# A change to a kernel

A Trainium2 kernel in raw Bass. Each change is traced through the code before it is run; then its result is given, and at the end why.

## The inputs

From the reference program:

~~~python
kernel_name = 'mk_conv_seq_d1_conv_nchw256_1f5c59'
~~~

The reference program's inputs, by name, type and shape:

~~~text
x: float32 [16, 256, 128, 128]
L0_conv_w_in: float32 [16, 256]
L0_conv_w_out: float32 [256, 16]
~~~

## The kernel

This version passes the check below.

~~~python
from contextlib import ExitStack
import itertools
import math
import numpy as np
import concourse.bass as bass
from concourse import mybir
ALU = mybir.AluOpType
ACT = mybir.ActivationFunctionType
AX_X = mybir.AxisListType.X
F32 = mybir.dt.float32
BF16 = mybir.dt.bfloat16
FP8 = mybir.dt.float8e4
U32 = mybir.dt.uint32
P = 128
B, C, H, W = 16, 256, 128, 128
M = 16
NK = C // P
ROWS = 8
TILES = H // ROWS
SLOTS = 23
SPARE = SLOTS - TILES
GROUPS = 4
MG = M // GROUPS
HW_ = W // 2 + 1
NBINS = 180
BAND = 32
BANDS = P // BAND
PARTS = 3
AHEAD = 2
WARM_BEFORE = {10: 8, 11: 12, 12: 14, 13: 16, 14: 18, 15: 18}
PAIRS = 2 * TILES
BLOCKS = 4
BLOCK_TILES = TILES // BLOCKS
BROWS = H // BLOCKS
CHUNK = 4
ROWS_AT = {0: (1, 0), 1: (1, 1), 4: (2, 0), 5: (2, 1), 8: (3, 0), 9: (3, 1)}
ORDER = [(t + i, k) for t in range(0, TILES, 2) for k in range(NK) for i in range(2)]
ADDED = {pair: n + 1 for n, pair in enumerate(ORDER)}
FIRST_STORES = 6
NEEDED = max(ADDED[t, k] for t in range(TILES - SPARE) for k in range(NK))
HIGH_RATIO, ALPHA, BETA = 0.3, 1.2, 0.8
NEAR2 = 15.0 ** 2
FAR2 = 165.0 ** 2
GAIN_STEP = (ALPHA - BETA) / 2
GAIN_BASE = BETA / GAIN_STEP
REACH = -NEAR2 * FAR2
NOT_A_PEAK = 2.0 ** -8
def spectrum_tables():
    kh = np.arange(H)
    kw = np.arange(HW_)
    wrap = lambda k: (k + 64) % 128 - 64
    y = np.stack([wrap(kh)[:, None] + 0 * kw, wrap(-kh)[:, None] + 0 * kw])
    x = np.stack([wrap(kw) + 0 * kh[:, None], wrap(-kw) + 0 * kh[:, None]])
    f = np.float32
    theta64 = np.arctan2(y.astype(np.float64), x.astype(np.float64))
    theta = (np.degrees(theta64 + math.pi) - 0.5).astype(f)
    high = np.sqrt((y * y + x * x).astype(f)) > f(HIGH_RATIO * 64)
    degrees = np.round(np.degrees(theta64 + math.pi) % 180.0, 9) % 180.0
    bins = np.clip(np.ceil(degrees) - 1, 0, NBINS - 1).astype(np.int64)
    bins = (bins + NBINS // 2) % NBINS
    bins[0][~high[0]] = -1
    bins[1][~high[1] | (x[0] == 0) | (x[0] == -64)] = -1
    assert abs(ALPHA - 1 - (1 - BETA)) < 1e-12
    reach = np.where(high[0], REACH, np.array([-1e30, 1e30])[:, None, None]).astype(f)
    to_columns = lambda a: np.ascontiguousarray(a.transpose(1, 0, 2))
    return to_columns(theta), to_columns(bins.astype(f)), to_columns(reach)
def column_tiers():
    bins = spectrum_tables()[1]
    tiers = []
    for first, end in itertools.pairwise((0, 20, 31, 42, 53, HW_)):
        reached = bins[:, :, first:end]
        reached = reached[reached >= 0]
        lo, hi = (0, NBINS) if first == 0 else (int(reached.min()), int(reached.max()) + 1)
        tiers.append((first, end, lo, hi))
    return tiers
def row_order():
    h = np.arange(H // 2).reshape(BLOCKS // 2, 2, BANDS, CHUNK)
    return h.transpose(0, 3, 2, 1).reshape(-1)
def transform_tables():
    n = np.arange(P)
    turn = 2 * math.pi / P
    cos = np.cos(turn * (np.outer(n, n) % P))
    sin = np.sin(turn * (np.outer(n, n) % P))
    fold_cos = np.cos(turn * (n[:64, None] + 0.5) * n)
    fold_sin = np.sin(turn * (n[:64, None] + 0.5) * n)
    re_rows = np.concatenate([2 * cos[1:64], cos[0:1]]) / P
    im_rows = np.concatenate([cos[64:65], -2 * sin[1:64]]) / P
    tables = {
        "cos_sin_cos_w": np.concatenate([cos[:, :HW_], -sin[:, :HW_], -cos[:, :HW_]], axis=1) / P,
        "fold": np.concatenate([fold_cos, fold_sin]),
        "back_h": np.concatenate([fold_cos.T[:, row_order()], fold_sin.T[:, row_order()]], axis=1),
        "back_w": GAIN_STEP * np.concatenate([re_rows, im_rows]),
        "sine_back_w": GAIN_STEP * np.concatenate([im_rows[1:], im_rows[0:1], -re_rows[63:], -re_rows[:63]]),
        "late_sine_back_w": -GAIN_STEP * np.concatenate([im_rows[1:], im_rows[0:1], -re_rows[63:], -re_rows[:63]]),
        "ident": np.eye(P),
        "gather": ((n % BAND < PARTS) * (1.0 / M / 4))[:, None],
    }
    ends = np.cumsum([a.shape[1] for a in tables.values()])
    places = {name: slice(int(end) - a.shape[1], int(end)) for (name, a), end in zip(tables.items(), ends)}
    return np.concatenate(list(tables.values()), axis=1).astype(np.float32), places
def spectral_filter(nc, x, w_in_t, w_out_t, mats, theta, bins, bin_numbers, reach, out):
    tiers = column_tiers()
    onehot_len = sum((end - first) * (hi - lo) for first, end, lo, hi in tiers)
    x_tiles = x.rearrange("b (k p) (t r) w -> b t p k (r w)", k=NK, r=ROWS)
    out_tiles = out.rearrange("b (k p) (t r) w -> b t p k (r w)", k=NK, r=ROWS)
    with ExitStack() as ctx:
        def sb(name, shape, dt=F32):
            return ctx.enter_context(nc.sbuf_tensor(name, shape, dt))
        def sem(name):
            return ctx.enter_context(nc.semaphore(name))
        xs = sb("x_slots", [P, SLOTS, NK, ROWS * W])
        mats_sb = sb("mats_sb", [P, mats.shape[1]])
        w_in_sb = sb("w_in_sb", [P, NK, BAND])
        w_out_sb = sb("w_out_sb", [P, 2, C])
        theta_sb = sb("theta_sb", [P, 2, HW_])
        onehot_sb = sb("onehot_sb", [P, onehot_len], FP8)
        first_bins = sb("first_column_bins", [P, NBINS], BF16)
        by_tier, at = [], 0
        free_slots = xs[:, TILES:SLOTS].rearrange("p s k n -> p (s k n)")
        neg_onehot = free_slots.bitcast(BF16)[:, 0:onehot_len]
        for first, end, lo, hi in tiers:
            n = (end - first) * (hi - lo)
            by_tier.append([a[:, at:at + n].rearrange("p (k b) -> p k b", k=end - first)
                            for a in (onehot_sb[:], neg_onehot)])
            at += n
        tables_at = (SPARE - 1) * NK * ROWS * W
        bins_sb = free_slots[:, tables_at:tables_at + 2 * HW_].rearrange("p (s k) -> p s k", s=2)
        numbers_sb = free_slots[:, tables_at + 256:tables_at + 256 + NBINS]
        reach_sb = sb("reach_sb", [P, 2, HW_])
        image = sb("image", [P, 2 * M * HW_])
        xt = image[:, 32:32 + M * H].rearrange("p (m h) -> p m h", m=M)
        half_done = image[:].rearrange("p (m c k) -> p m c k", m=M, c=2)
        late_rows = sb("late_rows", [P, M, ROWS])
        spectrum = sb("spectrum", [P, M, 2 * HW_])
        pc = sb("projected", [P, 2 * W])
        energy = pc[:, 0:NBINS]
        GW = MG * HW_
        room = sb("room", [P, 2 * 512])
        y_sb = [room[:, 512 * s:512 * s + 512] for s in range(2)]
        parts = sb("magnitude_parts", [P, PARTS * HW_ + BAND - PARTS], BF16)
        small = sb("small", [P, 4])
        top = sb("top", [P, 8])
        top_at = sb("top_at", [P, 8], U32)
        matrix = {name: mats_sb[:, columns] for name, columns in transform_tables()[1].items()}
        turned = spectrum[:].rearrange("p m k -> p (m k)")[:, 0:H * M]
        by_mode = turned.rearrange("p (h m) -> p m h", m=M)
        turned_rows = turned.rearrange("p (d b i n) -> p d b i n", d=2, b=BLOCKS // 2, i=CHUNK)
        squares = [image[:, g * 2 * GW:(g + 1) * 2 * GW].rearrange("p (c n) -> p c n", c=2) for g in range(GROUPS)]
        roots = [squares[g][:, 0] for g in range(GROUPS)]
        rest = room[:, 0:HW_]
        es = room[:, 68:250]
        level = room[:, 252:432]
        mask = room[:, 436:616]
        vals = room[:, 620:800]
        dist = room[:, 0:260].rearrange("p (n s k) -> p n s k", n=2, s=2)
        near = room[:, 264:394].rearrange("p (s k) -> p s k", s=2)
        inside = room[:, 396:526].rearrange("p (s k) -> p s k", s=2)
        gain = room[:, 528:528 + HW_]
        ps = ctx.enter_context(nc.psum_tensor("ps", [P, 8, 512], F32))
        expanded = [ps[:, 2 * n:2 * n + 2, :] for n in range(3)]
        pj = ps[:, 6, 0:2 * W]
        tr = ps[:, 6, 2 * W:4 * W].rearrange("p (r n) -> p r n", r=2)
        yp = ps[:, 7, :].rearrange("p (i n) -> p i n", i=CHUNK)
        half = [ps[:, 2 * g:2 * g + 2, 0:GW] for g in range(GROUPS)]
        back_h = [ps[:, g, :].rearrange("p (m n) -> p m n", m=MG) for g in range(GROUPS)]
        spec = [ps[:, 2 * g:2 * g + 2, 0:GW].rearrange("p c (m k) -> p c m k", m=MG) for g in range(GROUPS)]
        mag_sums = ps[:, 0, 0:HW_]
        e_bands = ps[:, 2, 0:NBINS]
        es_ps = ps[:, 1, 0:NBINS]
        tables_in = sem("tables_in")
        cleared = sem("cleared")
        x_loaded = [sem(f"x_loaded{s}") for s in range(SLOTS)]
        slot_free = [sem(f"slot_free{s}") for s in range(SLOTS)]
        projected = sem("projected_ready")
        pc_copied = sem("projected_copied")
        transposed = sem("transposed")
        xt_written = sem("projected_t_written")
        y_ready = sem("y_ready")
        y_copied = sem("y_copied")
        ex_ready = sem("expanded_ready")
        added = sem("added")
        folded = sem("folded")
        u_ready = sem("u_ready")
        u_copied = sem("u_copied")
        z_ready = sem("z_ready")
        z_copied = sem("z_copied")
        squared = sem("squared")
        squares_added = sem("squares_added")
        rooted = sem("rooted")
        modes_summed = sem("modes_summed")
        parts_ready = sem("parts_ready")
        energy_ready = sem("energy_ready")
        energy_copied = sem("energy_copied")
        bcast_ready = sem("bcast_ready")
        gained = sem("gained")
        v_ready = sem("v_ready")
        v_copied = sem("v_copied")
        vec = sem("vector_step")
        N_TABLES = 6 + 2 * BANDS
        class Batch:
            def __init__(self, number):
                self.number = number
            def at(self, per_batch, n):
                return per_batch * self.number + n
            def slot(self, t):
                return (TILES * self.number + t) % SLOTS
            def loads(self, t):
                return (TILES * self.number + t) // SLOTS + 1
            def freed(self, t):
                slot = self.slot(t)
                uses = (TILES * self.number + t) // SLOTS
                return 16 * (NK * uses + (1 if slot >= TILES else 0))
            def before(self):
                return Batch(self.number - 1)
        def batches(step):
            for number in range(B):
                step(Batch(number))
        block = ctx.enter_context(nc.Block())
        @block.sync
        def _(sp):
            sp.wait_ge(cleared, 2)
            sp.dma_start(w_in_sb[:, :, 0:M], w_in_t.rearrange("(k p) m -> p k m", k=NK)).then_inc(tables_in, 16)
            sp.dma_start(mats_sb[:], mats).then_inc(tables_in, 16)
            def load(b, t):
                slot = b.slot(t)
                if b.freed(t) > 0:
                    sp.wait_ge(slot_free[slot], b.freed(t))
                sp.dma_start(xs[:, slot], x_tiles[b.number, t]).then_inc(x_loaded[slot], 16)
            def store(b, n):
                t, k = ORDER[n]
                slot = b.slot(t)
                sp.wait_ge(added, b.at(PAIRS, n + 1))
                sp.dma_start(out_tiles[b.number, t][:, k], xs[:, slot, k]).then_inc(slot_free[slot], 16)
            def step(b):
                issued = 0
                for t in range(TILES):
                    if b.number > 0 and t >= SPARE:
                        due = min(FIRST_STORES + NK * (t - SPARE), NEEDED)
                        for n in range(issued, due):
                            store(b.before(), n)
                        issued = due
                    load(b, t)
                    if b.number == 0 and t == 0:
                        for n in range(2 * BANDS):
                            sp.dma_start(w_out_sb[M * n:M * n + M, n % 2, :], w_out_t).then_inc(tables_in, 16)
                        sp.dma_start(theta_sb[:], theta).then_inc(tables_in, 16)
                        sp.dma_start(bins_sb, bins).then_inc(tables_in, 16)
                        sp.dma_start(numbers_sb, bin_numbers).then_inc(tables_in, 16)
                        sp.dma_start(reach_sb[:], reach).then_inc(tables_in, 16)
                if b.number > 0:
                    for n in range(issued, PAIRS):
                        store(b.before(), n)
            batches(step)
            for n in range(PAIRS):
                store(Batch(B - 1), n)
            for slot in range(SLOTS):
                total = len(range(slot, B * TILES, SLOTS))
                sp.wait_ge(slot_free[slot], 16 * (NK * total + (1 if slot >= TILES else 0)))
        @block.tensor
        def _(pe):
            idle = matrix["ident"].bitcast(BF16)
            def project(b, t):
                pe.wait_ge(x_loaded[b.slot(t)], b.loads(t) * 16)
                if t >= 1:
                    pe.wait_ge(xt_written, b.at(TILES, t))
                for k in range(NK):
                    for j in range(BANDS):
                        rows = j if t < TILES // 2 else BANDS - 1 - j
                        mm = nc.tensor.matmul(pj[BAND * j:BAND * j + BAND, :], w_in_sb[:, k, :],
                                              xs[:, b.slot(t), k, 2 * W * rows:2 * W * rows + 2 * W],
                                              start=(k == 0), stop=(k == NK - 1),
                                              tile_position=(0, BAND * j), skip_group_check=True)
                mm.then_inc(projected, 1)
            def turn_tile(b, t):
                pe.wait_ge(pc_copied, b.at(TILES, t + 1))
                for r in range(2):
                    to = r if t < TILES // 2 else 1 - r
                    mm = nc.tensor.transpose(tr[:, to, :], pc[:, W * r:W * r + W], matrix["ident"])
                mm.then_inc(transposed, 1)
            def keep_warm(products, bank=7):
                for _ in range(products):
                    nc.tensor.matmul(ps[:, bank, 0:C], idle[:, 0:P], idle, start=True, stop=True,
                                     skip_group_check=True)
            def filter_rows(b, block, part):
                if part == 0:
                    if block == 0:
                        pe.wait_ge(v_copied, b.at(GROUPS, GROUPS))
                    else:
                        pe.wait_ge(y_copied, b.at(BLOCKS, block))
                late = block >= BLOCKS // 2
                half_block = BLOCKS - 1 - block if late else block
                for i in range(CHUNK // 2 * part, CHUNK // 2 * part + CHUNK // 2):
                    rows = CHUNK - 1 - i if late else i
                    for sine in range(2):
                        table = matrix["back_w" if not sine else "late_sine_back_w" if late else "sine_back_w"]
                        mm = nc.tensor.matmul(yp[:, i, :], turned_rows[:, sine, half_block, rows, :], table,
                                              start=(sine == 0), stop=(sine == 1), skip_group_check=True)
                if part == 1:
                    mm.then_inc(y_ready, 1)
            def expand(b, s):
                block = ORDER[2 * s][0] // BLOCK_TILES
                pe.wait_ge(y_copied, b.at(BLOCKS, block + 1))
                if s > 0:
                    pe.wait_ge(added, b.at(PAIRS, 2 * s - 1))
                for n in (2 * s, 2 * s + 1):
                    t, k = ORDER[n]
                    for i in range(2):
                        chunk = 2 * (t % BLOCK_TILES) + i
                        stands = 2 * BANDS - 1 - chunk if block >= BLOCKS // 2 else chunk
                        g, e = stands % BANDS, stands // BANDS
                        rows = slice(BAND * g, BAND * g + BAND)
                        mm = nc.tensor.matmul(expanded[n % 3][:, i, :], w_out_sb[rows, e, P * k:P * k + P],
                                              y_sb[block % 2][rows, :], start=True, stop=True,
                                              tile_position=(BAND * g, 0), skip_group_check=True)
                    mm.then_inc(ex_ready, 1)
            def stream(old, new):
                if old:
                    keep_warm(10, 5)
                    filter_rows(old, 0, 0)
                    filter_rows(old, 0, 1)
                    keep_warm(5, 5)
                ahead = AHEAD if old else 0
                for s in range(TILES + 1 if new else TILES):
                    if old and s < TILES:
                        expand(old, s)
                    if new and ahead <= s - 1:
                        turn_tile(new, s - 1)
                    if old and s in ROWS_AT:
                        filter_rows(old, *ROWS_AT[s])
                    if new and ahead <= s < TILES:
                        if s in WARM_BEFORE:
                            if old:
                                pe.wait_ge(y_copied, old.at(BLOCKS, BLOCKS))
                            keep_warm(WARM_BEFORE[s])
                        project(new, s)
                if new:
                    keep_warm(4)
            def transform(b):
                pe.wait_ge(folded, b.at(TILES // 2, TILES // 2))
                if b.number > 0:
                    pe.wait_ge(added, b.at(PAIRS, 0))
                for g in range(GROUPS):
                    for m in range(MG):
                        place = slice(2 * HW_ * (m % 2), 2 * HW_ * (m % 2) + 2 * HW_)
                        for d in range(2):
                            table = matrix["cos_sin_cos_w"][:, HW_ * d:HW_ * d + 2 * HW_]
                            mm = nc.tensor.matmul(half[g][64 * d:64 * d + 64, m // 2, place],
                                                  xt[:, MG * g + m, 64 * d:64 * d + 64], table,
                                                  start=True, stop=True, tile_position=(0, 64 * d),
                                                  skip_group_check=True)
                    mm.then_inc(u_ready, 1)
                for g in range(GROUPS):
                    pe.wait_ge(u_copied, b.at(GROUPS, g + 1))
                    for c in range(2):
                        mm = nc.tensor.matmul(spec[g][:, c], matrix["fold"], half_done[:, MG * g:MG * g + MG, c, :],
                                              start=True, stop=True, skip_group_check=True)
                    mm.then_inc(z_ready, 1)
            def sum_modes(b):
                pe.wait_ge(z_copied, b.at(2 * GROUPS, 2))
                for g in range(GROUPS):
                    pe.wait_ge(rooted, b.at(GROUPS, g + 1))
                    for m in range(MG):
                        mm = nc.tensor.matmul(mag_sums, matrix["ident"], roots[g][:, HW_ * m:HW_ * m + HW_],
                                              start=(g == 0 and m == 0), stop=(g == GROUPS - 1 and m == MG - 1),
                                              skip_group_check=True)
                    mm.then_inc(modes_summed, 1)
            def sum_bins(b):
                if b.number == 0:
                    pe.wait_ge(slot_free[SLOTS - 1], 16)
                pe.wait_ge(parts_ready, b.at(1, 1))
                columns = [(first + i, lo, hi, table[:, i]) for (first, end, lo, hi), (table, _) in
                           zip(tiers, by_tier) for i in range(end - first)]
                for k, lo, hi, counts in columns:
                    j = k % BANDS
                    mm = nc.tensor.matmul(e_bands[BAND * j:BAND * j + BAND, lo:hi],
                                          parts[:, PARTS * k:PARTS * k + BAND],
                                          counts if k else first_bins[:],
                                          start=(k < BANDS), stop=(k >= HW_ - BANDS),
                                          tile_position=(0, BAND * j), skip_group_check=True)
                mm.then_inc(energy_ready, 1)
                keep_warm(3, 3)
                pe.wait_ge(energy_copied, b.at(2, 2))
                everywhere = matrix["gather"].to_broadcast([P, P])
                for n, shift in enumerate((0, 0, 1, -1)):
                    to = slice(max(shift, 0), NBINS + min(shift, 0))
                    of = slice(max(-shift, 0), NBINS + min(-shift, 0))
                    mm = nc.tensor.matmul(es_ps[:, to], everywhere, energy[:, of],
                                          start=(n == 0), stop=(n == 3), skip_group_check=True)
                mm.then_inc(bcast_ready, 1)
                pe.wait_ge(z_copied, b.at(2 * GROUPS, 2 * GROUPS))
            def back(b):
                for g in range(GROUPS):
                    pe.wait_ge(gained, b.at(GROUPS, g + 1))
                    for m in range(MG):
                        mm = nc.tensor.matmul(back_h[g][:, m, :], spectrum[:, MG * g + m, 1:1 + P], matrix["back_h"],
                                              start=True, stop=True, skip_group_check=True)
                    mm.then_inc(v_ready, 1)
            def step(b):
                if b.number > 0:
                    for t in range(AHEAD):
                        project(b, t)
                        keep_warm(4)
                        turn_tile(b, t)
                        keep_warm(6)
                    keep_warm(2)
                    back(b.before())
                stream(b.before() if b.number > 0 else None, b)
                transform(b)
                sum_modes(b)
                keep_warm(6, 1)
                sum_bins(b)
            pe.wait_ge(cleared, 2)
            pe.wait_ge(tables_in, 16 * N_TABLES)
            batches(step)
            back(Batch(B - 1))
            stream(Batch(B - 1), None)
        @block.scalar
        def _(act):
            def copy_projected(b, t):
                act.wait_ge(projected, b.at(TILES, t + 1))
                nc.scalar.copy(pc[:], pj).then_inc(pc_copied, 1)
            def write_turned(b, t):
                act.wait_ge(transposed, b.at(TILES, t + 1))
                if t > TILES // 2:
                    act.wait_ge(folded, b.at(TILES // 2, t - TILES // 2))
                to = xt[:, :, ROWS * t:ROWS * t + ROWS] if t < TILES // 2 else late_rows[:]
                rows = to.rearrange("p m (j r) -> p r j m", r=2)
                src = tr.rearrange("p r (j m) -> p r j m", j=BANDS)[:, :, :, 0:M]
                nc.scalar.copy(rows, src).then_inc(xt_written, 1)
            def copy_rows(b, block):
                act.wait_ge(y_ready, b.at(BLOCKS, block + 1))
                if block >= 2:
                    act.wait_ge(ex_ready, b.at(PAIRS, 2 * BLOCK_TILES * (block - 1)))
                nc.scalar.copy(y_sb[block % 2].rearrange("p (i n) -> p i n", i=CHUNK), yp).then_inc(y_copied, 1)
            def stream(old, new):
                if old:
                    copy_rows(old, 0)
                ahead = AHEAD if old else 0
                for s in range(TILES + 1 if new else TILES):
                    if new and ahead <= s - 1:
                        write_turned(new, s - 1)
                    if old and s in ROWS_AT and ROWS_AT[s][1] == 1:
                        copy_rows(old, ROWS_AT[s][0])
                    if new and ahead <= s < TILES:
                        copy_projected(new, s)
            def transform(b):
                for g in range(GROUPS):
                    act.wait_ge(u_ready, b.at(GROUPS, g + 1))
                    to = half_done[:, MG * g:MG * g + MG].rearrange("p (i m) c k -> p i (m c k)", i=2)
                    nc.scalar.copy(to, half[g]).then_inc(u_copied, 1)
                def square(g):
                    act.wait_ge(z_ready, b.at(GROUPS, g + 1))
                    for c in (1, 0):
                        nc.scalar.activation(squares[g][:, c].rearrange("p (m k) -> p m k", m=MG),
                                             spec[g][:, c], ACT.Square).then_inc(squared, 1)
                def root(g):
                    act.wait_ge(squares_added, b.at(GROUPS, g + 1))
                    nc.scalar.activation(roots[g], squares[g][:, 0], ACT.Sqrt).then_inc(rooted, 1)
                square(0)
                square(1)
                for g in range(2, GROUPS):
                    root(g - 2)
                    square(g)
                root(GROUPS - 2)
                root(GROUPS - 1)
            def copy_energy(b):
                act.wait_ge(energy_ready, b.at(1, 1))
                n = NBINS // 2
                nc.scalar.copy(energy[:, 0:n], e_bands[:, n:NBINS]).then_inc(energy_copied, 1)
                nc.scalar.copy(energy[:, n:NBINS], e_bands[:, 0:n]).then_inc(energy_copied, 1)
            def back(b):
                act.wait_ge(v_ready, b.at(GROUPS, GROUPS))
                for g in range(2):
                    nc.scalar.copy(by_mode[:, MG * g:MG * g + MG, :], back_h[g]).then_inc(v_copied, 1)
            def step(b):
                if b.number > 0:
                    for t in range(AHEAD):
                        copy_projected(b, t)
                        write_turned(b, t)
                    back(b.before())
                stream(b.before() if b.number > 0 else None, b)
                transform(b)
                copy_energy(b)
            nc.scalar.preload_act_table(ACT.Sqrt)
            batches(step)
            back(Batch(B - 1))
            stream(Batch(B - 1), None)
        @block.vector
        def _(dve):
            nc.vector.memset(w_in_sb[:], 0.0).then_inc(cleared, 1)
            nc.vector.memset(w_out_sb[:], 0.0).then_inc(cleared, 1)
            nc.vector.memset(parts[:], 0.0).then_inc(vec, 1)
            nc.vector.memset(small[:], 0.0).then_inc(vec, 1)
            dve.wait_ge(vec, 2)
            dve.wait_ge(tables_in, 16 * N_TABLES)
            for (first, end, lo, hi), (k_bins, neg_bins) in zip(tiers, by_tier):
                shape = [P, end - first, hi - lo]
                numbers = numbers_sb[:, None, lo:hi].to_broadcast(shape)
                for s, to in enumerate((k_bins, neg_bins)):
                    nc.vector.tensor_tensor(to, numbers, bins_sb[:, s, first:end, None].to_broadcast(shape),
                                            ALU.is_equal, saturate=False).then_inc(vec, 1)
            first_only = 2 + 2 * len(tiers)
            dve.wait_ge(vec, first_only)
            nc.vector.tensor_tensor(onehot_sb[:], onehot_sb[:], neg_onehot,
                                    ALU.add, saturate=False).then_inc(vec, 1)
            SETUP = first_only + 1
            dve.wait_ge(vec, SETUP)
            for i in range(SPARE):
                some = slice(NBINS * i // SPARE, NBINS * (i + 1) // SPARE)
                nc.vector.tensor_copy(first_bins[:, some], onehot_sb[:, some]).then_inc(slot_free[TILES + i], 16)
            STEPS = 22
            def stream(old, new):
                def fold(t):
                    dve.wait_ge(xt_written, new.at(TILES, t + 1))
                    h = ROWS * (TILES - 1 - t)
                    upper = xt[:, :, h:h + ROWS]
                    nc.vector.tensor_tensor(xt[:, :, 64 + h:64 + h + ROWS], upper, late_rows[:], ALU.subtract)
                    nc.vector.tensor_tensor(upper, upper, late_rows[:], ALU.add).then_inc(folded, 1)
                def add(n):
                    dve.wait_ge(ex_ready, old.at(PAIRS, n + 1))
                    t, k = ORDER[n]
                    rows = xs[:, old.slot(t), k, :].rearrange("p (i n) -> p i n", i=2)
                    nc.vector.tensor_tensor(rows, expanded[n % 3], rows, ALU.add).then_inc(added, 1)
                for s in range(TILES + 1 if new else TILES):
                    if old and s < TILES:
                        add(2 * s)
                        add(2 * s + 1)
                    if new and TILES // 2 <= s - 1:
                        fold(s - 1)
            def copy_spectrum(g):
                for c in range(2):
                    nc.vector.tensor_copy(spectrum[:, MG * g:MG * g + MG, HW_ * c:HW_ * c + HW_],
                                          spec[g][:, c]).then_inc(z_copied, 1)
            def transform(b):
                def add_squares(g):
                    dve.wait_ge(squared, b.at(2 * GROUPS, 2 * g + 2))
                    nc.vector.tensor_tensor(squares[g][:, 0], squares[g][:, 0], squares[g][:, 1],
                                            ALU.add).then_inc(squares_added, 1)
                for g in range(GROUPS):
                    add_squares(g)
                    if g < GROUPS - 2:
                        copy_spectrum(g)
            def direct(b):
                taken = [0]
                def note(ins):
                    taken[0] += 1
                    ins.then_inc(vec, 1)
                def settle():
                    dve.wait_ge(vec, b.at(STEPS, SETUP + taken[0]))
                def link(ins):
                    note(ins)
                    settle()
                dve.wait_ge(modes_summed, b.at(GROUPS, GROUPS))
                part = parts[:, 0:PARTS * HW_].rearrange("p (k i) -> p i k", i=PARTS)
                link(nc.vector.tensor_copy(part[:, 0], mag_sums))
                link(nc.vector.tensor_tensor(rest, mag_sums, part[:, 0], ALU.subtract))
                link(nc.vector.tensor_copy(part[:, 1], rest))
                nc.vector.tensor_tensor(part[:, 2], rest, part[:, 1], ALU.subtract).then_inc(parts_ready, 1)
                for g in range(GROUPS - 2, GROUPS):
                    copy_spectrum(g)
                dve.wait_ge(bcast_ready, b.at(1, 1))
                note(nc.vector.tensor_copy(es[:, 0:1], es_ps[:, NBINS - 1:NBINS]))
                note(nc.vector.tensor_copy(es[:, 181:182], es_ps[:, 0:1]))
                link(nc.vector.tensor_tensor_reduce(out=es[:, 1:181], in0=es_ps,
                                                    in1=small[:, 3:4].to_broadcast([P, NBINS]), scale=1.0,
                                                    scalar=0.0, op0=ALU.add, op1=ALU.add, accum_out=small[:, 0:1]))
                note(nc.vector.tensor_scalar(small[:, 1:2], small[:, 0:1], 1.0 / NBINS, None, ALU.mult))
                link(nc.vector.tensor_tensor(level, es[:, 0:180], es[:, 2:182], ALU.max))
                link(nc.vector.scalar_tensor_tensor(out=mask, in0=level, scalar=small[:, 1:2], in1=es[:, 1:181],
                                                    op0=ALU.max, op1=ALU.is_lt))
                link(nc.vector.scalar_tensor_tensor(out=vals, in0=mask, scalar=NOT_A_PEAK, in1=es[:, 1:181],
                                                    op0=ALU.max, op1=ALU.mult))
                link(nc.vector.max(top[:], vals))
                note(nc.vector.tensor_scalar(small[:, 2:3], top[:, 1:2], small[:, 1:2], -1e30, ALU.is_le, ALU.mult))
                link(nc.vector.max_index(top_at[:], top[:], vals))
                note(nc.vector.tensor_scalar(dist[:, 0], theta_sb[:], top_at[:, 0:1], None, ALU.subtract))
                link(nc.vector.tensor_scalar(dist[:, 1], theta_sb[:], top_at[:, 1:2], None, ALU.subtract))
                link(nc.vector.tensor_tensor(dist, dist, dist, ALU.mult))
                link(nc.vector.scalar_tensor_tensor(out=dist, in0=dist, scalar=NEAR2 + FAR2, in1=dist,
                                                    op0=ALU.subtract, op1=ALU.mult))
                link(nc.vector.scalar_tensor_tensor(out=near, in0=dist[:, 1], scalar=small[:, 2:3], in1=dist[:, 0],
                                                    op0=ALU.add, op1=ALU.max))
                link(nc.vector.tensor_tensor(inside, near, reach_sb[:], ALU.is_ge))
                link(nc.vector.scalar_tensor_tensor(out=gain, in0=inside[:, 0], scalar=GAIN_BASE, in1=inside[:, 1],
                                                    op0=ALU.add, op1=ALU.add))
                ends = spectrum[:].rearrange("p m (c k) -> p m c k", c=2)[:, :, :, 0:HW_:HW_ - 1]
                note(nc.vector.tensor_tensor(ends, ends,
                                             gain[:, None, None, 0:HW_:HW_ - 1].to_broadcast([P, M, 2, 2]), ALU.mult))
                ends_scaled = taken[0]
                re_0, re_64, im_0, im_64 = (spectrum[:, :, k] for k in (0, HW_ - 1, HW_, 2 * HW_ - 1))
                for g in range(GROUPS):
                    modes = slice(MG * g, MG * g + MG)
                    between = spectrum[:, modes, :].rearrange("p m (c k) -> p m c k", c=2)[:, :, :, 1:HW_ - 1]
                    ins = nc.vector.tensor_tensor(between, between,
                                                  gain[:, None, None, 1:HW_ - 1].to_broadcast([P, MG, 2, HW_ - 2]),
                                                  ALU.mult)
                    if g > 0:
                        ins.then_inc(gained, 1)
                    else:
                        dve.wait_ge(vec, b.at(STEPS, SETUP + ends_scaled))
                        link(nc.vector.tensor_tensor(im_0, im_0, re_64, ALU.add))
                        nc.vector.tensor_tensor(re_64, re_0, im_64, ALU.subtract).then_inc(gained, 1)
                assert taken[0] == STEPS, taken[0]
                dve.wait_ge(v_ready, b.at(GROUPS, GROUPS))
                for g in range(2, GROUPS):
                    nc.vector.tensor_copy(by_mode[:, MG * g:MG * g + MG, :], back_h[g]).then_inc(v_copied, 1)
            def step(b):
                stream(b.before() if b.number > 0 else None, b)
                transform(b)
                direct(b)
            batches(step)
            stream(Batch(B - 1), None)
_INS = ["x", "w_in_t", "w_out_t", "mats", "theta", "bins", "bin_numbers", "reach"]
def kernel(x, L0_conv_w_in, L0_conv_w_out):
    import concourse.bacc as bacc
    from concourse.bass_utils import run_bass_kernel_spmd
    theta, bins, reach = spectrum_tables()
    bin_numbers = np.tile(np.arange(NBINS, dtype=np.float32), (P, 1))
    arrays = dict(zip(_INS, [
        np.ascontiguousarray(x), np.ascontiguousarray(np.asarray(L0_conv_w_in).T),
        np.ascontiguousarray(np.asarray(L0_conv_w_out).T), transform_tables()[0], theta, bins, bin_numbers,
        reach,
    ]))
    nc = bacc.Bacc("TRN2", target_bir_lowering=False, num_devices=1, dynamic_dma_scratch_size=1024)
    args = [nc.dram_tensor(f"in_{n}", a.shape, mybir.dt.from_np(a.dtype), kind="ExternalInput").ap()
            for n, a in arrays.items()]
    out = nc.dram_tensor("out_0", (B, C, H, W), F32, kind="ExternalOutput").ap()
    spectral_filter(nc, *args, out)
    r = run_bass_kernel_spmd(nc, [{f"in_{n}": a for n, a in arrays.items()}], core_ids=[0])
    return r.results[0]["out_0"]
~~~

## The check

Each version is built for the chip and then run in the instruction-level simulator with its race detector on. The run must end, and the outputs must be finite and agree with the reference within bounds. A version can fail by a data race, a semaphore race, a deadlock, NaN or inf, wrong values, a read of memory that it has not written, or a refusal by the build. The simulator fills memory that was never written with NaN and refuses most reads of bytes that still belong to an earlier tile.

## Change 1, to the kernel above

~~~diff
--- before.py
+++ after.py
@@ -29,12 +29,12 @@
 AHEAD = 2
 WARM_BEFORE = {10: 8, 11: 12, 12: 14, 13: 16, 14: 18, 15: 18}
 PAIRS = 2 * TILES
-BLOCKS = 4
+BLOCKS = 8
 BLOCK_TILES = TILES // BLOCKS
 BROWS = H // BLOCKS
-CHUNK = 4
-ROWS_AT = {0: (1, 0), 1: (1, 1), 4: (2, 0), 5: (2, 1), 8: (3, 0), 9: (3, 1)}
-ORDER = [(t + i, k) for t in range(0, TILES, 2) for k in range(NK) for i in range(2)]
+CHUNK = 2
+ROWS_AT = {BLOCK_TILES * (block - 1): block for block in range(1, BLOCKS)}
+ORDER = [(t, k) for t in range(TILES) for k in range(NK)]
 ADDED = {pair: n + 1 for n, pair in enumerate(ORDER)}
 FIRST_STORES = 6
 NEEDED = max(ADDED[t, k] for t in range(TILES - SPARE) for k in range(NK))
@@ -136,7 +136,7 @@
         energy = pc[:, 0:NBINS]
         GW = MG * HW_
         room = sb("room", [P, 2 * 512])
-        y_sb = [room[:, 512 * s:512 * s + 512] for s in range(2)]
+        y_sb = [room[:, 256 * s:256 * s + 256] for s in range(4)]
         parts = sb("magnitude_parts", [P, PARTS * HW_ + BAND - PARTS], BF16)
         small = sb("small", [P, 4])
         top = sb("top", [P, 8])
@@ -160,7 +160,7 @@
         expanded = [ps[:, 2 * n:2 * n + 2, :] for n in range(3)]
         pj = ps[:, 6, 0:2 * W]
         tr = ps[:, 6, 2 * W:4 * W].rearrange("p (r n) -> p r n", r=2)
-        yp = ps[:, 7, :].rearrange("p (i n) -> p i n", i=CHUNK)
+        yp = ps[:, 7, 0:CHUNK * W].rearrange("p (i n) -> p i n", i=CHUNK)
         half = [ps[:, 2 * g:2 * g + 2, 0:GW] for g in range(GROUPS)]
         back_h = [ps[:, g, :].rearrange("p (m n) -> p m n", m=MG) for g in range(GROUPS)]
         spec = [ps[:, 2 * g:2 * g + 2, 0:GW].rearrange("p c (m k) -> p c m k", m=MG) for g in range(GROUPS)]
@@ -281,43 +281,44 @@
                 for _ in range(products):
                     nc.tensor.matmul(ps[:, bank, 0:C], idle[:, 0:P], idle, start=True, stop=True,
                                      skip_group_check=True)
-            def filter_rows(b, block, part):
-                if part == 0:
-                    if block == 0:
-                        pe.wait_ge(v_copied, b.at(GROUPS, GROUPS))
-                    else:
-                        pe.wait_ge(y_copied, b.at(BLOCKS, block))
+            def filter_rows(b, block):
+                if block == 0:
+                    pe.wait_ge(v_copied, b.at(GROUPS, GROUPS))
+                else:
+                    pe.wait_ge(y_copied, b.at(BLOCKS, block))
                 late = block >= BLOCKS // 2
                 half_block = BLOCKS - 1 - block if late else block
-                for i in range(CHUNK // 2 * part, CHUNK // 2 * part + CHUNK // 2):
+                for i in range(CHUNK):
                     rows = CHUNK - 1 - i if late else i
                     for sine in range(2):
                         table = matrix["back_w" if not sine else "late_sine_back_w" if late else "sine_back_w"]
                         mm = nc.tensor.matmul(yp[:, i, :], turned_rows[:, sine, half_block, rows, :], table,
                                               start=(sine == 0), stop=(sine == 1), skip_group_check=True)
-                if part == 1:
-                    mm.then_inc(y_ready, 1)
-            def expand(b, s):
-                block = ORDER[2 * s][0] // BLOCK_TILES
+                mm.then_inc(y_ready, 1)
+            def expand(b, t):
+                block = t // BLOCK_TILES
                 pe.wait_ge(y_copied, b.at(BLOCKS, block + 1))
-                if s > 0:
-                    pe.wait_ge(added, b.at(PAIRS, 2 * s - 1))
-                for n in (2 * s, 2 * s + 1):
-                    t, k = ORDER[n]
-                    for i in range(2):
-                        chunk = 2 * (t % BLOCK_TILES) + i
-                        stands = 2 * BANDS - 1 - chunk if block >= BLOCKS // 2 else chunk
-                        g, e = stands % BANDS, stands // BANDS
-                        rows = slice(BAND * g, BAND * g + BAND)
-                        mm = nc.tensor.matmul(expanded[n % 3][:, i, :], w_out_sb[rows, e, P * k:P * k + P],
-                                              y_sb[block % 2][rows, :], start=True, stop=True,
-                                              tile_position=(BAND * g, 0), skip_group_check=True)
-                    mm.then_inc(ex_ready, 1)
+                if t > 0:
+                    pe.wait_ge(added, b.at(PAIRS, NK * t - 1))
+                for turn in range(2):
+                    for k in range(NK):
+                        for bank in range(2):
+                            part = 2 * bank + (turn + k) % 2
+                            chunk = BANDS * (t % BLOCK_TILES) + part
+                            stands = 2 * BANDS - 1 - chunk if block >= BLOCKS // 2 else chunk
+                            g, e = stands % BANDS, stands // BANDS
+                            rows = slice(BAND * g, BAND * g + BAND)
+                            columns = slice(256 * (part % 2), 256 * (part % 2) + 256)
+                            mm = nc.tensor.matmul(expanded[(NK * t + k) % 3][:, bank, columns],
+                                                  w_out_sb[rows, e, P * k:P * k + P], y_sb[block % 4][rows, :],
+                                                  start=True, stop=True, tile_position=(BAND * g, 0),
+                                                  skip_group_check=True)
+                        if turn == 1:
+                            mm.then_inc(ex_ready, 1)
             def stream(old, new):
                 if old:
                     keep_warm(10, 5)
-                    filter_rows(old, 0, 0)
-                    filter_rows(old, 0, 1)
+                    filter_rows(old, 0)
                     keep_warm(5, 5)
                 ahead = AHEAD if old else 0
                 for s in range(TILES + 1 if new else TILES):
@@ -326,7 +327,7 @@
                     if new and ahead <= s - 1:
                         turn_tile(new, s - 1)
                     if old and s in ROWS_AT:
-                        filter_rows(old, *ROWS_AT[s])
+                        filter_rows(old, ROWS_AT[s])
                     if new and ahead <= s < TILES:
                         if s in WARM_BEFORE:
                             if old:
@@ -429,9 +430,9 @@
                 nc.scalar.copy(rows, src).then_inc(xt_written, 1)
             def copy_rows(b, block):
                 act.wait_ge(y_ready, b.at(BLOCKS, block + 1))
-                if block >= 2:
-                    act.wait_ge(ex_ready, b.at(PAIRS, 2 * BLOCK_TILES * (block - 1)))
-                nc.scalar.copy(y_sb[block % 2].rearrange("p (i n) -> p i n", i=CHUNK), yp).then_inc(y_copied, 1)
+                if block >= 4:
+                    act.wait_ge(ex_ready, b.at(PAIRS, NK * BLOCK_TILES * (block - 3)))
+                nc.scalar.copy(y_sb[block % 4].rearrange("p (i n) -> p i n", i=CHUNK), yp).then_inc(y_copied, 1)
             def stream(old, new):
                 if old:
                     copy_rows(old, 0)
@@ -439,8 +440,8 @@
                 for s in range(TILES + 1 if new else TILES):
                     if new and ahead <= s - 1:
                         write_turned(new, s - 1)
-                    if old and s in ROWS_AT and ROWS_AT[s][1] == 1:
-                        copy_rows(old, ROWS_AT[s][0])
+                    if old and s in ROWS_AT:
+                        copy_rows(old, ROWS_AT[s])
                     if new and ahead <= s < TILES:
                         copy_projected(new, s)
             def transform(b):
~~~

### Trace

1. The hunks in order.
 - Constants: `BLOCKS` 4→8, so `BLOCK_TILES` 2 and `BROWS` 16. `CHUNK` becomes 2. `ROWS_AT` becomes `{BLOCK_TILES*(block-1): block}`. `ORDER` becomes plain (t, k).
 - `y_sb`: four buffers of 256 columns in `room` instead of two of 512.
 - `yp`: bank 7, columns 0:256.
 - `filter_rows`: no parts, one `y_ready` per block.
 - `expand`: per tile t, four 256-column parts per channel half, in two turns, into `expanded` banks 0-5; waits on `y_copied` and `added`.
 - PE `stream`: calls `filter_rows(old, ROWS_AT[s])`.
 - ACT `copy_rows`: `y_sb[block % 4]`, `ex_ready` wait from block 4 on.
 - ACT `stream`: one `copy_rows` per `ROWS_AT` entry.

2. Row order. `row_order` reshapes 64 rows to (4, 2, 4, 2), so h = 16·block + 8e + 2g + i, emitted as (block, i, g, e). `turned_rows` splits 2048 columns as d=2, b=4, i=2, n=128, with n = 32g + 16e + m. Each lhsT is thus [128, 128], and `yp[:, i, :]` is 128 columns. Band g holds e=0 in its first 16 partitions and e=1 in the rest, matching `w_out_sb[M * n:M * n + M, n % 2, :]`. The layout agrees.

3. Late blocks. Row 127−h lies in block 7−hb at offset 15−(8e+2g+i), which is chunk 7−(4e+g), row 1−i. The code has `half_block = BLOCKS - 1 - block`, `stands = 2 * BANDS - 1 - chunk` = 7−chunk, and `rows = CHUNK - 1 - i`. These match. A tile's part p covers flat columns 256p to 256p+255; bank p//2 and columns 256·(p%2) put it there, as the unchanged `add` reads it.

4. Do the `expanded` buffers rotate safely? Tile t writes n = 2t and 2t+1. Buffer (2t+1)%3 was last read by add n = 2t−2, which requires added ≥ 2t−1. The wait is `NK * t - 1` = 2t−1. For t=1 it is 1, and for t=15 it is 29. This closes for both turns, since the wait precedes them all.

5. Do different row tiles collide in one bank? For t=0 the order is: k0 parts 0, 2; k1 parts 1, 3; then k0 parts 1, 3; k1 parts 0, 2. Bank 0 receives part 0 from row tile 0, and three matmuls later part 1 from row tile 32. The Trainium skill's PSUM page says that writes from different row tiles into one bank × quadrant can collide and that software must order them. No semaphore stands between these two. The second one uses row tile 32, which the k1 part 1 matmul of equal length has just occupied. The TensorE page says matmuls start and end in program order, so part 0 has ended before that k1 matmul ends, and the second bank-0 write is held behind it by its row group. The order rests on array occupancy; whether the detector accepts that cannot be read from the code. It stays a possible fault, no more.

6. `start=True` in the second turn clears the written bits of part 0's columns in the same bank. Each part is a single start/stop product with nothing accumulated later, and the bits are cleared without touching the data. The values survive.

7. Are the `y_sb` buffers reused safely? Block 4 overwrites buffer 0, and its wait is ex_ready ≥ 4·(4−3) = 4, the four pairs of tiles 0 and 1. Block 7 waits for 16, which covers block 3. Four buffers fill exactly the 1024 columns of `room`. The `gain` and `dist` reads on the vector engine precede `gained`, then `v_ready`, `v_copied` and `y_ready`, so the first copy is ordered. Later vector writes to `room` follow the wait for the last `ex_ready`.

8. Stores and slots. With (t, k) order, `NEEDED` covers tiles 0-8 and is 18. For load t=7, due is 6, tile 0 needs 2. For t=15, due is min(22, 18) = 18. Tile t−7 needs 2(t−6) stores against 6+2(t−7), which is enough everywhere up to the cap of 18, the exact need at t=15.

9. The schedule of filtered blocks. `ROWS_AT` is {0:1, 2:2, 4:3, 6:4, 8:5, 10:6, 12:7}. Block b is expanded from s=2b, two steps after its filtering, so the `y_copied` wait in `expand` is satisfiable: at s=2 it needs 2, and block 1 was filtered at s=0; at s=14 it needs 8, filtered at s=12.

10. Other waits on `y_copied` in `stream`. After the filtering comes `if s in WARM_BEFORE: if old: pe.wait_ge(y_copied, old.at(BLOCKS, BLOCKS))`. `WARM_BEFORE` is unchanged, with first key 10. Formerly the last filtering was at s=9, so all four copies could arrive before s=10. Can the wait now be met at s=10?

11. Take batch 1, old = batch 0. The threshold is 8·0+8 = 8. Before that wait at s=10 the PE has issued `filter_rows` for blocks 0 to 6 (block 6 in this same step), so `y_ready` reaches 7. ACT's `copy_rows(old, 7)` waits for y_ready ≥ 8, so `y_copied` stops at 7. The eighth `y_ready` comes only from `filter_rows(old, 7)` at s=12 on this PE stream, behind the wait.

12. Could anything else raise `y_copied`? `copy_rows` is its only incrementer, and the next batch's copies come later. The condition `new and ahead <= s < TILES` holds for s=10 in batch 1, and `old` is truthy, so the wait is issued. The PE stops; ACT stops for lack of `projected`, the vector engine for `ex_ready` or `xt_written`, and SP for `added`. Batch 0 alone skips it, having no `old`.

13. Weighing. The arithmetic, buffers and store order hold. The row-tile sharing of a bank in step 5 is met earlier, at the first `expand`, but is ordered by the row groups and is only possible. The wait for 8 with 7 obtainable is certain on every schedule, so the forecast is a deadlock in batch 1 at s=10.

Verdict before the run: it deadlocks (chance of passing: 2 in 100).

### Result

The version failed with a data race.

~~~text
PsumBankConflict: PSUM bank conflict (core 0): PE WRITE(ps) and the earlier PE WRITE(ps) both use PSUM bank 0, partitions 0-31, and nothing orders them: the earlier instruction is PE instruction #462 and engine PE is only synchronized with PE instructions through #456. PSUM collision: two Tensor Engine matmuls from different row tiles (stationary operands at SBUF partitions 0 and 32, tiling mode 32x128) write the same PSUM bank quadrant (partitions 0-127 and 0-127) without ordering. The PE array runs different row tiles of one tiling mode concurrently; on trn2 this is NRT error 1004 (PSUM_COLLISION) at 4 or more fp32 columns per matmul and silently wrong sums at 1-2 columns.
Prior Instruction I-2147 :  PE Matmult wait:S[y_copied]>=1 out=[dt.float32@ps_set:[[4096, 128], [1, 256]]] in=[dt.float32@room_set:[[1024, 32], [1, 256]], dt.float32@w_out_sb_set:[[512, 32], [1, 128]]] start_tensor_calc=True stop_tensor_calc=True tile_size=(32, 128) tile_position=(0, 0) 
Current Instruction I-2151 :  PE Matmult out=[dt.float32@ps_set+256:[[4096, 128], [1, 256]]] in=[dt.float32@room_set+32768:[[1024, 32], [1, 256]], dt.float32@w_out_sb_set+16384:[[512, 32], [1, 128]]] start_tensor_calc=True stop_tensor_calc=True tile_size=(32, 128) tile_position=(32, 0) 
~~~

## Trying a fix

Step 5 names this: I-2147 (row tile 0) and I-2151 (row tile 32) write bank 0, synchronized only through #456. Array occupancy is no ordering; each bank needs one row tile, so neighbouring chunks should share a band. Steps 10-12's `y_copied` wait must count only filtered blocks.

~~~diff
--- before.py
+++ after.py
@@ -75,6 +75,6 @@
     return tiers
 def row_order():
-    h = np.arange(H // 2).reshape(BLOCKS // 2, 2, BANDS, CHUNK)
-    return h.transpose(0, 3, 2, 1).reshape(-1)
+    h = np.arange(H // 2).reshape(BLOCKS // 2, BANDS, 2, CHUNK)
+    return h.transpose(0, 3, 1, 2).reshape(-1)
 def transform_tables():
     n = np.arange(P)
@@ -307,5 +307,5 @@
                             chunk = BANDS * (t % BLOCK_TILES) + part
                             stands = 2 * BANDS - 1 - chunk if block >= BLOCKS // 2 else chunk
-                            g, e = stands % BANDS, stands // BANDS
+                            g, e = stands // 2, stands % 2
                             rows = slice(BAND * g, BAND * g + BAND)
                             columns = slice(256 * (part % 2), 256 * (part % 2) + 256)
@@ -332,5 +332,5 @@
                         if s in WARM_BEFORE:
                             if old:
-                                pe.wait_ge(y_copied, old.at(BLOCKS, BLOCKS))
+                                pe.wait_ge(y_copied, old.at(BLOCKS, min(s // BLOCK_TILES + 2, BLOCKS)))
                             keep_warm(WARM_BEFORE[s])
                         project(new, s)
~~~

Chunk 2g + e now stands in band g, so both column halves of a bank come from one row tile; mirrored chunks 7 - chunk pair likewise. The `added` wait orders reuse of a bank by another band. The warm-up waits become 7, 7, then 8, each obtainable, and still protect bank 7 from the copy. The new risk is a wrong row permutation, but table and `expand` change together. A further hidden fault is the smaller remaining risk. Chance of passing: 90 in 100.

The patched version passed the check.

The pass confirms that the bank conflict is gone and that the kernel ends with right values; the patched version was not run on a chip. The patch cures the fault without an added semaphore. It gives up the spread of one tile's products over four bands: two remain. "each bank needs one row tile" is too strong: a wait between the turns could also order the writes. The wait hunk was not tested alone.

## Why change 1 failed

The rule is in the message and on the Trainium skill's PSUM page: writes from different row tiles of one tiling mode into one PSUM bank quadrant need ordering by software. Before the change one 512-column matmul filled each bank, so each filling had one row tile, and the `added` wait ordered the next filling behind it.

Harm on a chip is unclear. The page reports error 1004, measured at 4 or more fp32 columns per matmul, and here three matmuls stand between the writes. This spacing was not run on a chip.

The trace in hindsight. Step 5 went wrong. It found the exact pair and then let "the second bank-0 write is held behind it by its row group" stand in for synchronization. The PSUM page says that different row tiles may not access one bank at the same time and that software must ensure the ordering. The printed loop has no wait between the turns, so the data race could be forecast, and it is reached at s=0 of batch 1. Step 5 also says that part 1 comes three matmuls later; three stand between, so it is the fourth.

Step 13 ranked this below the later wait, which decided the forecast. The second fault of steps 10 to 12 recounts correctly: at s=10 `y_ready` can reach 7 while the wait needs `y_copied` 8. That hang was not run, because the bank conflict stops the simulation first. The patched version lacks it: its wait asks for `min(s // BLOCK_TILES + 2, BLOCKS)` copies, the number of blocks filtered by that step.

To carry over. When one PSUM bank quadrant comes to be filled by several row-tiled matmuls of one tiling mode, compute the row tile of each writer of that bank quadrant and look for a synchronizing wait or an explicit drain between differing ones. Matmul program order and an argument from row-group occupancy do not replace it for this check.
